# A change to a kernel

A Trainium2 kernel in Tile for eight cores. Each change is traced through the code before it is run; then its result is given, and at the end why.

## The inputs

From the reference program:

~~~python
kernel_name = 'mk_adj_resnorm_d4_adj_r2_b09a2d'
~~~

The reference program's inputs, by name, type and shape, before any split over the cores:

~~~text
x: bfloat16 [1354, 128]
adj: bfloat16 [1354, 1354]
L0_gnn_Wq: bfloat16 [1024, 128]
L0_gnn_Wk: bfloat16 [1024, 128]
L0_gnn_Wv: bfloat16 [1024, 128]
L0_gnn_Wo: bfloat16 [128, 1024]
L1_gnn_W: bfloat16 [128, 128]
L1_gnn_b: bfloat16 [128]
L2_gnn_kernel: bfloat16 [128, 128]
L2_gnn_bias: bfloat16 [128]
L3_gnn_v_node_feats: bfloat16 [4096, 128]
L3_gnn_uv_W1: bfloat16 [128, 128]
L3_gnn_uv_b1: bfloat16 [128]
L3_gnn_uv_W2: bfloat16 [128, 128]
L3_gnn_uv_b2: bfloat16 [128]
L3_gnn_uv_W3: bfloat16 [128, 128]
L3_gnn_uv_b3: bfloat16 [128]
L3_gnn_vu_W1: bfloat16 [128, 128]
L3_gnn_vu_b1: bfloat16 [128]
L3_gnn_vu_W2: bfloat16 [128, 128]
L3_gnn_vu_b2: bfloat16 [128]
L3_gnn_vu_W3: bfloat16 [128, 128]
L3_gnn_vu_b3: bfloat16 [128]
~~~

## The kernel

This version passes the check below.

~~~python
from contextlib import ExitStack, nullcontext
import math
import numpy as np
import ml_dtypes
import concourse.bass as bass
from concourse import mybir
from concourse.kernels.custom_comms import mesh
BF = mybir.dt.bfloat16
F32 = mybir.dt.float32
ACT = mybir.ActivationFunctionType
ALU = mybir.AluOpType
N, D, H, C = 1354, 128, 16, 8
L = 170
MP = 124
T = 11
GROUPS = [list(range(8))]
LIMIT = 64.0
SCALE = 128 ** -0.5
def input_shard_spec():
    return {}
def _consts():
    cb = np.zeros((128, 320), np.float32)
    cb[:, :128] = np.eye(128)
    cb[:, 128:256] = 1.0 / 128
    for p in range(128):
        for t in range(T):
            cb[p, 256 + t] = 1.0 if 11 * p + t < N else 0.0
        for i in range(16):
            cb[p, 272 + i] = 0.0 if (i % 2 == 1 and p >= 84 and (i // 2) % 4 < 3) else 1.0
        for v in range(4):
            cb[p, 288 + v] = 1.0 if (p // 8) % 4 == v else 0.0
        for r in range(8):
            cb[p, 304 + 2 * r] = 1.0 if r % 4 > 0 else 0.0
            cb[p, 305 + 2 * r] = 1.0 if r % 4 < 3 else 0.0
    cf = np.eye(128, dtype=np.float32) - 1.0 / 128
    return cb.astype(ml_dtypes.bfloat16), cf
def kernel(tc, ins, outs):
    nc = tc.nc
    out = outs[0]
    x, adj = ins["x"], ins["adj"]
    pid = nc.sync.partition_id()
    off = nc.sync.snap((pid * 677) // 4)
    base = nc.sync.snap((pid % 4) * 32)
    base_s = nc.scalar.snap((nc.scalar.partition_id() % 4) * 32)
    pid_v = nc.vector.partition_id()
    cb_np, cf_np = _consts()
    cbd = nc.inline_tensor(cb_np, name="cb")
    cfd = nc.inline_tensor(cf_np, name="cf")
    NCH = L * 128
    YS = (NCH + 16) * 8
    ybuf = nc.dram_tensor("ybuf", [3 * YS], BF)
    obuf = nc.dram_tensor("obuf", [(96 + NCH + 128) * 8], BF)
    def dr(t, offset, ap):
        return bass.AP(t, offset, ap)
    def sub(ap, offset, dims):
        return bass.AP(ap.tensor, ap.offset + offset, [ap.ap[0]] + dims)
    with (
        tc.sbuf_pool(name="const", bufs=1) as cp,
        tc.sbuf_pool(name="big", bufs=1) as big,
        ExitStack() as pe_order,
    ):
        cb = cp.tile([128, 320], BF, name="cb")
        cf = cp.tile([128, 128], F32, name="cf")
        ident = cb[:, 0:128]
        onesm = cb[:, 128:256]
        x2 = cp.tile([85, 2, 128], BF, name="x2")
        ar = cp.tile([85, 2, 1364], BF, name="ar")
        xT = cp.tile([128, L], BF, name="xT")
        wq = [cp.tile([128, 8, 128], BF, name=f"w{i}") for i in range(3)]
        wo = cp.tile([128, 1024], BF, name="wo")
        adjm = cp.tile([85, 16, L], BF, name="adjm")
        cbf = cp.tile([128, 64], F32, name="cbf")
        woT = cp.tile([128, 8, 128], BF, name="woT")
        dum = cp.tile([128, 1], F32, name="dum")
        zpad = cp.tile([16, 64], BF, name="zpad")
        warm = cp.tile([128, 128], BF, name="warm")
        ET = big.tile([128, 8, T, L], BF, name="ET")
        kT = [big.tile([128, T, MP], BF, name=f"kT{v}") for v in range(4)]
        kU = big.tile([128, T, MP], BF, name="kU")
        qT = big.tile([128, T * MP], BF, name="qT")
        Vx = big.tile([128, H, T, 32], BF, name="Vx")
        nc.vector.memset(zpad[:], 0.0)
        nc.gpsimd.dma_start(out=wq[2][:], in_=ins["L0_gnn_Wv"][:, :].rearrange("(p b) k -> p b k", b=8))
        nc.scalar.dma_start(out=cb[:], in_=cbd[:, :])
        nc.sync.dma_start(out=x2[:], in_=x[bass.ds(off, L), :].rearrange("(p s) d -> p s d", s=2))
        nc.sync.dma_start(out=ar[:, :, :N], in_=adj[bass.ds(off, L), :].rearrange("(p s) m -> p s m", s=2))
        nc.scalar.dma_start(out=wq[1][:], in_=ins["L0_gnn_Wk"][:, :].rearrange("(p b) k -> p b k", b=8))
        nc.scalar.dma_start(out=wq[0][:], in_=ins["L0_gnn_Wq"][:, :].rearrange("(p b) k -> p b k", b=8))
        nc.vector.memset(warm[:], 0.0)
        nc.vector.memset(ar[:, :, N:], 0.0)
        nc.gpsimd.memset(Vx[:].rearrange("p h t c -> p (h t c)").bitcast(F32), 0.0)
        nc.vector.tensor_copy(cbf[:], cb[:, 256:320])
        pe_order.enter_context(tc.manual_schedule(engines={mybir.EngineType.PE}))
        with (
            tc.psum_pool(name="psS", bufs=2) as psS,
            tc.psum_pool(name="psA", bufs=2) as psA,
        ):
            with tc.sbuf_pool(name="pro", bufs=1) as pro:
                pw = psA.tile([128, 512], F32, name="A")
                for _ in range(36):
                    nc.tensor.matmul(pw[:, :128], warm[:], warm[:], start=True, stop=True)
                nc.gpsimd.dma_start(out=dr(ybuf, NCH * 8, [[YS, 3], [64, 2], [1, 64]]), in_=zpad[:6])
                wT = [pro.tile([128, 1024], BF, name=f"wT{i}") for i in range(3)]
                def wtrans(i):
                    for h_, pool, nm, cpy in ((0, psS, "S", nc.vector.tensor_copy), (1, psA, "A", nc.scalar.copy)):
                        pt = pool.tile([128, 4, 128], BF, name=nm)
                        for b in range(4):
                            nc.tensor.transpose(pt[:, b, :], wq[i][:, 4 * h_ + b, :], ident)
                        cpy(wT[i][:].rearrange("k (j b) -> k b j", b=8)[:, 4 * h_:4 * h_ + 4], pt[:])
                def proj(i, q):
                    Y = (big if i == 2 else pro).tile([85, 2, 1024], BF, name=f"Y{i}")
                    for s_ in range(2):
                        for hlf in range(2):
                            ps = psA.tile([128, 512], F32, name="A")
                            nc.tensor.matmul(ps[:85, :], xT[:, 85 * s_:85 * s_ + 85], wT[i][:, 512 * hlf:512 * hlf + 512], start=True, stop=True)
                            (nc.scalar.copy if hlf else nc.vector.tensor_copy)(Y[:, s_, 512 * hlf:512 * hlf + 512], ps[:85, :])
                    q.dma_start(out=dr(ybuf, i * YS, [[1024, 85], [85 * 1024, 2], [1, 1024]]), in_=Y[:])
                def chunks(i, q, b_):
                    c_ = big.tile([MP, H, 88], BF, name=f"cc{i}")
                    q.dma_start(out=c_[:], in_=dr(ybuf, b_ * 8 + i * YS, [[88, MP], [N * 8, H], [1, 88]]))
                    return c_
                pt = psA.tile([128, 2, 128], BF, name="A")
                for s_ in range(2):
                    nc.tensor.transpose(pt[:, s_, :85], x2[:, s_, :], ident[:85, :85])
                nc.vector.tensor_copy(xT[:].rearrange("k (p s) -> k s p", s=2), pt[:, :, :85])
                wtrans(1)
                wtrans(0)
                proj(1, nc.sync)
                proj(0, nc.sync)
                kc = chunks(1, nc.sync, base)
                qc = chunks(0, nc.sync, base)
                wtrans(2)
                proj(2, nc.sync)
                vc = chunks(2, nc.sync, base)
                def flip(c_, dst):
                    c2 = pro.tile([MP, T, H, 8], BF, name="c2", bufs=2)
                    cv = c_[:].rearrange("p h (t c) -> p t h c", c=8)
                    for t0, nt, cpy in ((0, 6, nc.vector.tensor_copy), (6, 5, nc.scalar.copy)):
                        nc.vector.tensor_copy(c2[:, t0:t0 + nt], cv[:, t0:t0 + nt])
                        p_ = psA.tile([128, 6, 128], BF, name="A")
                        for j in range(nt):
                            nc.tensor.transpose(p_[:, j, :MP], c2[:, t0 + j].rearrange("p h c -> p (h c)"), ident[:MP, :MP])
                        cpy(dst[:, t0:t0 + nt], p_[:, :nt, :MP])
                Em = big.tile([128, T, L], BF, name="Em")
                def expo(t0, nt):
                    pt = psS.tile([128, 12, 2, 128], BF, name="S")
                    for t in range(t0, t0 + nt):
                        for s_ in range(2):
                            nc.tensor.transpose(pt[:MP, t, s_, :85], ar[:, s_, t::T][:, :MP], ident[:85, :85])
                    nc.scalar.activation(
                        Em[:MP, t0:t0 + nt, :].rearrange("p t (l s) -> p t l s", s=2),
                        pt[:MP, t0:t0 + nt, :, :85].rearrange("p t s l -> p t l s"), ACT.Exp, scale=2.0)
                expo(0, 6)
                flip(kc, kU)
                expo(6, 5)
                nc.vector.tensor_scalar(kT[0][:], kU[:], cbf[:, 32:33], None, ALU.mult)
                flip(qc, qT[:].rearrange("c (p t) -> c t p", t=T))
                lock = pro.tile([1, 8], BF, name="lock")
                landed = nc.gpsimd.tensor_copy(lock[:], qc[0:1, 0, 0:8])
                issue_q = tc.issue_after(landed.ins)
                with issue_q:
                  mesh.tile_mesh_allgather_device(
                      tc, ET[:MP].rearrange("p r t l -> p r (t l)"), Em[:MP].rearrange("p t l -> p (t l)"),
                      "R p f -> S p R f", replica_groups=GROUPS)
                for v in range(1, 4):
                    nc.vector.tensor_scalar(kT[v][:], kU[:], cbf[:, 32 + v:33 + v], None, ALU.mult)
                for g in range(4):
                    nc.vector.tensor_tensor(
                        Vx[:MP, g::4, :, 0:8],
                        vc[:, g::4, :].rearrange("p h (t c) -> p h t c", c=8),
                        cbf[:MP, :T].unsqueeze(1).unsqueeze(3).to_broadcast([MP, 4, T, 8]), ALU.mult)
                    nc.vector.tensor_copy(
                        Vx[:MP, g::4, :, 8], cbf[:MP, :T].unsqueeze(1).to_broadcast([MP, 4, T]))
            stat = big.tile([128, 4], BF, name="stat")
            safe = big.tile([1, 1], mybir.dt.int32, name="safe")
            gp = big
            Wall = cp.tile([128, 8, 128], BF, name="Wall")
            brow = cp.tile([1, 8, 128], BF, name="brow")
            onesr = cp.tile([1, L], BF, name="onesr")
            gate = kT[3][:, 0, 0:8]
            nc.gpsimd.tensor_copy(Wall[:, :, 0], gate)
            nc.gpsimd.tensor_copy(brow[:, :, 0], gate[0:1, :])
            nc.gpsimd.tensor_copy(wo[:, 0:8], gate)
            nc.gpsimd.tensor_copy(cf[:, 0:8], gate)
            nc.gpsimd.memset(onesr[:], 1.0)
            nc.sync.dma_start(out=wo[:], in_=ins["L0_gnn_Wo"][:, :])
            nc.sync.dma_start(out=cf[:], in_=cfd[:, :])
            wnames = ["L1_gnn_W", "L2_gnn_kernel"] + [f"L3_gnn_{d}_W{i}" for d in ("uv", "vu") for i in (1, 2, 3)]
            bnames = ["L1_gnn_b", "L2_gnn_bias"] + [f"L3_gnn_{d}_b{i}" for d in ("uv", "vu") for i in (1, 2, 3)]
            W = {}
            for i, nm in enumerate(wnames):
                W[nm] = Wall[:, i, :]
                nc.sync.dma_start(out=Wall[:, i, :], in_=ins[nm][:, :])
            for i, nm in enumerate(bnames):
                nc.sync.dma_start(out=brow[:, i, :], in_=ins[nm][:].unsqueeze(0))
            nc.sync.dma_start(out=dr(obuf, 0, [[48, 16], [1, 48]]), in_=zpad[:, :48])
            nc.sync.dma_start(out=dr(obuf, (96 + H * N) * 8, [[64, 16], [1, 64]]), in_=zpad[:, :64])
            epsc = cp.tile([128, 1], F32, name="epsc")
            halfW = cp.tile([128, 128], BF, name="halfW")
            nc.gpsimd.memset(epsc[:], 1e-5)
            nc.gpsimd.tensor_scalar(halfW[:], W["L1_gnn_W"], 0.5, None, ALU.mult)
            with tc.sbuf_pool(name="att", bufs=4) as att, nullcontext():
                pend = []
                step = [0]
                bg = []
                cur = [None]
                bg_ok = [0]
                def prep_w():
                    hold = []
                    parts = []
                    for b0 in range(0, 8, 2):
                        def tr(b0=b0):
                            if not hold:
                                hold.append(psA.tile([128, 8, 128], BF, name="A"))
                            for b in (b0, b0 + 1):
                                nc.tensor.transpose(hold[0][:, b, :], wo[:, 128 * b:128 * b + 128], ident)
                            if b0 == 6:
                                nc.vector.tensor_copy(woT[:], hold[0][:])
                        parts.append(tr)
                    bg.append(parts)
                def prep_adj(i0):
                    hold = []
                    parts = []
                    for i in range(i0, i0 + 4):
                        def tr(i=i):
                            if not hold:
                                hold.append(psA.tile([85, 4, 2, 128], BF, name="A"))
                            pt = hold[0]
                            o = (677 * (i // 2)) // 4 + 85 * (i % 2)
                            for s_ in range(2):
                                nc.tensor.transpose(pt[:, i - i0, s_, :85], ar[:, s_, o:o + 85], ident[:85, :85])
                            if i == i0 + 3:
                                nc.vector.tensor_tensor(
                                    adjm[:, i0:i0 + 4, :].rearrange("p t (l s) -> p t s l", s=2), pt[:, :, :, :85],
                                    cbf[:85, 16 + i0:20 + i0].unsqueeze(2).unsqueeze(3).to_broadcast([85, 4, 2, 85]), ALU.mult)
                        parts.append(tr)
                    bg.append(parts)
                def later(d, f):
                    pend.append((step[0] + d, f))
                def tick():
                    step[0] += 1
                    due = [e for e in pend if e[0] <= step[0]]
                    pend[:] = [e for e in pend if e[0] > step[0]]
                    for _, f in due:
                        f()
                    bg_ok[0] += 1
                    if bg and bg_ok[0] in (11, 26, 41) and step[0] > 45:
                        for k_, f in enumerate(bg.pop(0)):
                            later(k_ + 1, f)
                def stats():
                    nc.gpsimd.memset(stat[:], 0.0)
                    for j, c_ in ((0, qc), (1, kc)):
                        n2 = big.tile([MP, H * T, 8], BF, name=f"n2{j}")
                        nc.gpsimd.tensor_copy(n2[:, 0:8, 0], cur[0][:, 0, 0:8])
                        cv = c_[:].rearrange("p h (t c) -> p (h t) c", c=8)
                        nc.gpsimd.tensor_tensor(n2[:], cv, cv, ALU.mult)
                        for w_ in (4, 2, 1):
                            nc.gpsimd.tensor_tensor(n2[:, :, :w_], n2[:, :, :w_], n2[:, :, w_:2 * w_], ALU.add)
                        def top(j=j, n2=n2):
                            nc.vector.tensor_copy(stat[:MP, j:j + 1], cur[0][:, 0, 0:1])
                            nc.vector.reduce_max(stat[:MP, j:j + 1], n2[:, :, 0], mybir.AxisListType.X)
                        later(28 + 8 * j, top)
                    amx = big.tile([85, 4], F32, name="amx")
                    def part(j):
                        nc.vector.tensor_copy(amx[:, j:j + 1], cur[0][0:85, 0, 0:1])
                        nc.vector.tensor_reduce(
                            amx[:, j:j + 1], ar[:, j // 2, 682 * (j % 2):682 * (j % 2) + 682], mybir.AxisListType.X, ALU.max,
                            apply_absolute_value=True)
                    def share():
                        nc.vector.reduce_max(stat[:85, 2:3], amx[:], mybir.AxisListType.X)
                        stg = big.tile([128, 8, 4], BF, name="stg")
                        mesh.tile_mesh_allgather_device(tc, stg[:], stat[:], "R p f -> S p R f", replica_groups=GROUPS)
                        bg.append([lambda: bound(stg)])
                    for j in range(4):
                        later((1, 5, 32, 40)[j], lambda j=j: part(j))
                    later(46, share)
                def bound(stg):
                    stm = big.tile([128, 4], BF, name="stm")
                    nc.vector.reduce_max(stm[:], stg[:].rearrange("p r j -> p j r"), mybir.AxisListType.X)
                    ps = psA.tile([1, 3, 128], F32, name="A")
                    for j in range(3):
                        nc.tensor.matmul(ps[:, j, :], stm[:, j:j + 1], ident, start=True, stop=True)
                    b_ = gp.tile([1, 8], F32, name="b_")
                    nc.vector.reduce_max(b_[:, 0:3], ps[:], mybir.AxisListType.X)
                    nc.vector.tensor_tensor(b_[:, 3:4], b_[:, 0:1], b_[:, 1:2], ALU.mult)
                    nc.vector.tensor_scalar(b_[:, 4:5], b_[:, 2:3], -2.0, LIMIT, ALU.mult, ALU.add)
                    nc.vector.tensor_tensor(b_[:, 5:6], b_[:, 4:5], b_[:, 4:5], ALU.mult)
                    nc.vector.scalar_tensor_tensor(b_[:, 6:7], b_[:, 3:4], SCALE * SCALE, b_[:, 5:6], ALU.mult, ALU.is_le)
                    nc.vector.tensor_scalar(b_[:, 4:5], b_[:, 4:5], 0.0, None, ALU.is_ge)
                    nc.vector.tensor_tensor(safe[:], b_[:, 6:7], b_[:, 4:5], ALU.mult)
                prep_w()
                for i0 in range(0, 16, 4):
                    prep_adj(i0)
                for g in range(4):
                    if g == 1:
                        later(20, stats)
                    bg_ok[0] = 0
                    for R0, nR in ((0, 3), (5, 3), (3, 2)):
                        w = L * nR
                        rsl = slice(R0, R0 + nR)
                        rstep = 169 if nR == 3 else 170
                        accs = []
                        units = [(t, hh) for t in range(T) for hh in range(4)]
                        for c0 in range(0, 44, 3):
                            us = units[c0:c0 + 3]
                            nu = len(us)
                            S = psS.tile([128, 3, 512], F32, name="S")
                            for j, (t, hh) in enumerate(us):
                                qq = qT[32 * hh:32 * hh + 32, :]
                                nc.tensor.matmul(
                                    S[:MP, j, :w], kT[g][32 * hh:32 * hh + 32, t, :],
                                    sub(qq, (677 * R0) // 4, [[rstep, nR], [1, L]]), start=True, stop=True)
                            P = att.tile([MP, 3, w], BF, name="P", bufs=12)
                            P2 = att.tile([MP, 3, w], BF, name="P2", bufs=7)
                            cur[0] = P2
                            nc.scalar.activation(P[:, :nu, :], S[:MP, :nu, :w], ACT.Exp, scale=SCALE)
                            for jj, (t, hh) in enumerate(us):
                                nc.vector.tensor_tensor(
                                    P2[:, jj, :].rearrange("p (r l) -> p r l", l=L),
                                    P[:, jj, :].rearrange("p (r l) -> p r l", l=L),
                                    ET[:MP, rsl, t, :], ALU.mult)
                            def pv(us=us, P2=P2, accs=accs, w=w, g=g):
                                if not accs:
                                    accs.append(psA.tile([128, 512], F32, name="A"))
                                acc = accs[0]
                                for j, (t, hh) in enumerate(us):
                                    nc.tensor.matmul(
                                        acc[32 * hh:32 * hh + 32, :w], Vx[:MP, 4 * hh + g, t, :], P2[:, j, :],
                                        start=(t == 0), stop=(t == T - 1))
                            n_ = step[0]
                            later(max(4, math.ceil(7.5 + 0.76 * n_) - n_), pv)
                            tick()
                        n0, lo, np_ = {0: (0, 0, 127), 5: (847, 1, 127), 3: (507, 0, 85)}[R0]
                        OT = att.tile([128, 508], BF, name="OT", bufs=3)
                        if nR == 3:
                            nc.gpsimd.memset(OT[:, 507:508], 1.0)
                        def ev(accs=accs, OT=OT, nR=nR, lo=lo):
                            lw = 169 if nR == 3 else L
                            nc.vector.tensor_copy(
                                OT[:, :lw * nR].rearrange("c (r l) -> c r l", l=lw),
                                accs[0][:, :L * nR].rearrange("c (r l) -> c r l", l=L)[:, :, lo:lo + lw])
                        def flipO(OT=OT, np_=np_, g=g, n0=n0, nR=nR):
                            pm = psA.tile([128, 4, 4, 32], BF, name="A")
                            for j in range(4):
                                nc.tensor.transpose(
                                    pm[:np_, j].rearrange("p a b -> p (a b)"), OT[:, j:4 * np_:4], ident)
                            Og = att.tile([128, 4, 4, 8], BF, name="Og", bufs=3)
                            rec = att.tile([128, 4, 4], F32, name="rec", bufs=3)
                            nc.vector.reciprocal(rec[:np_], pm[:np_, :, :, 8])
                            nc.vector.tensor_tensor(
                                Og[:np_].rearrange("p h t c -> p t h c"), pm[:np_, :, :, 0:8],
                                rec[:np_].unsqueeze(3).to_broadcast([np_, 4, 4, 8]), ALU.mult)
                            pieces = ((0, 0, 126, 4), (0, 126, 1, 3)) if nR == 3 else ((0, 0, 43, 4), (1, 43, 42, 4))
                            for q, p0, pn_, nt in pieces:
                                (nc.sync, nc.scalar if g == 3 else nc.sync)[q].dma_start(
                                    out=dr(obuf, (96 + g * N + n0 + 4 * p0) * 8, [[32, pn_], [4 * N * 8, 4], [1, 8 * nt]]),
                                    in_=Og[p0:p0 + pn_, :, 0:nt].rearrange("p h t c -> p h (t c)"))
                        d_ = 3 if step[0] > 20 else 7
                        later(d_, ev)
                        later(d_ + (3 if nR == 3 else 2), flipO)
                for _ in range(12):
                    tick()
        ok = nc.values_load(safe[0:1, 0:1], min_val=0, max_val=1, skip_runtime_bounds_check_because="a product of two comparison results, 0 or 1")
        with tc.If(ok == 0):
            with (
                tc.sbuf_pool(name="slow", bufs=1) as sl,
                tc.psum_pool(name="slp", bufs=1) as sp,
                tc.For_i(0, H, 1) as h,
            ):
                hT = []
                for c_ in (kc, qc):
                    p_ = sp.tile([8, 12, 128], BF, name="f")
                    for t in range(T):
                        nc.tensor.transpose(p_[:, t, :MP], c_[:, bass.ds(h, 1), 8 * t:8 * t + 8].rearrange("p o c -> p (o c)"), ident[:MP, :MP])
                    d_ = sl.tile([8, T * MP], BF, name=f"h{len(hT)}")
                    nc.vector.tensor_copy(d_[:].rearrange("c (p t) -> c t p", t=T), p_[:, :T, :MP])
                    hT.append(d_)
                vh = sl.tile([MP, T, 32], BF, name="vh")
                nc.vector.tensor_copy(vh[:], Vx[:MP, bass.ds(h, 1), :, :].rearrange("p o t c -> p (o t) c"))
                with tc.For_i(0, T, 1) as i:
                    ad = sl.tile([MP, T * MP], BF, name="ad")
                    nc.vector.memset(ad[:, N:], -1e30)
                    nc.sync.dma_start(out=ad[:, :N], in_=adj[bass.ds(i * 123, MP), :])
                    nc.vector.tensor_scalar(ad[:], ad[:], 2.0, None, ALU.mult)
                    qn = sl.tile([8, MP], BF, name="qn")
                    nc.vector.tensor_copy(qn[:], hT[1][:, bass.ds(i * 123, MP)])
                    S = sp.tile([128, 3, 512], F32, name="S")
                    kv = hT[0][:].rearrange("c (p t) -> c t p", t=T)
                    E = sl.tile([MP, T, MP], F32, name="E")
                    for b in range(3):
                        nt = min(4, T - 4 * b)
                        o_ = S[:MP, b, :MP * nt].rearrange("n (t p) -> n t p", p=MP)
                        nc.tensor.matmul(o_, qn[:], kv[:, 4 * b:4 * b + nt, :], start=True, stop=True)
                        nc.vector.scalar_tensor_tensor(
                            E[:, 4 * b:4 * b + nt, :], o_, SCALE,
                            ad[:].rearrange("n (p t) -> n t p", t=T)[:, 4 * b:4 * b + nt, :], ALU.mult, ALU.add)
                    mx = sl.tile([MP, 1], F32, name="mx")
                    nc.vector.tensor_reduce(mx[:], E[:], mybir.AxisListType.XY, ALU.max, negate=True)
                    Pb = sl.tile([MP, T, MP], BF, name="Pb")
                    nc.scalar.activation(Pb[:], E[:], ACT.Exp, bias=mx[:])
                    p_ = sp.tile([128, 12, 128], BF, name="t")
                    for t in range(T):
                        nc.tensor.transpose(p_[:MP, t, :MP], Pb[:, t, :], ident[:MP, :MP])
                    PT = sl.tile([MP, T, MP], BF, name="PT")
                    nc.vector.tensor_copy(PT[:], p_[:MP, :T, :MP])
                    O = sp.tile([128, 32], F32, name="O")
                    for t in range(T):
                        nc.tensor.matmul(O[:MP], PT[:, t, :], vh[:, t, :], start=(t == 0), stop=(t == T - 1))
                    nc.vector.reciprocal(mx[:], O[:MP, 8:9])
                    ob = sl.tile([MP, 8], BF, name="ob")
                    nc.vector.tensor_scalar(ob[:], O[:MP, 0:8], mx[:], None, ALU.mult)
                    nc.sync.dma_start(out=obuf[bass.ds((i * 123 + h * N + 96) * 8, MP * 8)].rearrange("(p c) -> p c", c=8), in_=ob[:])
        with (
            tc.sbuf_pool(name="tail", bufs=2) as tl,
            tc.psum_pool(name="psN", bufs=1) as psN,
            tc.psum_pool(name="psT", bufs=2) as psT,
        ):
            def dmy(n):
                pw = psN.tile([128, 128], F32, name="V")
                for _ in range(n):
                    nc.tensor.matmul(pw[:], warm[:], warm[:], start=True, stop=True)
            Or0 = tl.tile([128, 1024], BF, name="Or0")
            Or1 = tl.tile([42, 1024], BF, name="Or1")
            nc.sync.dma_start(out=Or0[:], in_=dr(obuf, 768 - base * 8, [[1024, 128], [1, 1024]]))
            nc.scalar.dma_start(out=Or1[:], in_=dr(obuf, 768 - base_s * 8 + 128 * 1024, [[1024, 42], [1, 1024]]))
            OTr = tl.tile([128, 8, L], BF, name="OTr")
            dmy(44)
            pt = [psN.tile([128, 4, 256], BF, name=f"N{q_}") for q_ in range(2)]
            for jb in range(8):
                nc.tensor.transpose(pt[jb // 4][:, jb % 4, 0:128], Or0[:, 128 * jb:128 * jb + 128], ident)
            for jb in range(8):
                nc.tensor.transpose(pt[jb // 4][:, jb % 4, 128:170], Or1[:, 128 * jb:128 * jb + 128], ident[:42, :42])
                if jb % 4 == 3:
                    (nc.scalar.copy if jb == 3 else nc.vector.tensor_copy)(OTr[:, jb - 3:jb + 1], pt[jb // 4][:, :, :L])
            nc.scalar.activation(dum[:], OTr[:, 0, 0:1], ACT.Sqrt, bias=epsc[:], scale=0.0)
            py = psT.tile([128, 176], F32, name="T")
            for jb in range(8):
                nc.tensor.matmul(py[:, :L], woT[:, jb, :], OTr[:, jb, :], start=(jb == 0), stop=(jb == 7))
            dmy(16)
            edge = tl.tile([128, 2], BF, name="edge", bufs=1)
            edges = tl.tile([128, 8, 2], BF, name="edges", bufs=1)
            nc.vector.tensor_copy(edge[:], py[:, 0:L:L - 1])
            mesh.tile_mesh_allgather_device(tc, edges[:], edge[:], "R p f -> S p R f", replica_groups=GROUPS)
            zt = tl.tile([128, L], F32, name="zt")
            nc.vector.tensor_tensor(zt[:], py[:, :L], xT[:], ALU.add)
            emask = tl.tile([128, 2], F32, name="emask", bufs=1)
            nc.vector.tensor_copy(emask[:], cbf[:, bass.ds(48 + 2 * pid_v, 2)])
            prv = edges[:].rearrange("p r f -> p (r f)")[:, bass.ds(nc.vector.snap(((pid_v + 7) % 8) * 2 + 1), 1)]
            nxt = edges[:].rearrange("p r f -> p (r f)")[:, bass.ds(nc.vector.snap(((pid_v + 1) % 8) * 2), 1)]
            nc.vector.scalar_tensor_tensor(zt[:, 0:1], prv, emask[:, 0:1], zt[:, 0:1], ALU.mult, ALU.add)
            nc.vector.scalar_tensor_tensor(zt[:, L - 1:L], nxt, emask[:, 1:2], zt[:, L - 1:L], ALU.mult, ALU.add)
            def nat(rhs, *aT):
                pn = [psN.tile([85, 128], F32, name=f"N{s_}") for s_ in range(2)]
                for s_ in range(2):
                    for i, a in enumerate(aT):
                        nc.tensor.matmul(pn[s_][:], a[:, 85 * s_:85 * s_ + 85], rhs,
                                         start=(i == 0), stop=(i == len(aT) - 1))
                return pn
            def gather(send, j=None, n=28):
                ps = None if j is None else biased(j)
                X = tl.tile([85, 8, 2, 128], BF, name="X")
                mesh.tile_mesh_allgather_device(
                    tc, X[:].rearrange("p r s d -> p r (s d)"), send[:].rearrange("p s d -> p (s d)"),
                    "R p f -> S p R f", replica_groups=GROUPS)
                dmy(n)
                return X, ps
            def evac_send(pn):
                send = tl.tile([85, 2, 128], BF, name="send")
                nc.scalar.copy(send[:, 0], pn[0][:])
                nc.vector.tensor_copy(send[:, 1], pn[1][:])
                return send
            def biased(j, name="T"):
                ps = psT.tile([128, 176], F32, name=name)
                nc.tensor.matmul(ps[:, :L], brow[:, j, :], onesr[:], start=True, stop=False)
                return ps
            def adjmm(X, j):
                X, ps = X
                for i in range(16):
                    nc.tensor.matmul(ps[:, :L], X[:, i // 2, i % 2, :], adjm[:, i, :], start=False, stop=(i == 15))
                return ps
            def lin(pss, Wt, *rhs):
                for i, a in enumerate(rhs):
                    for ps in pss:
                        nc.tensor.matmul(ps[:, :L], Wt, a[:, :L], start=False, stop=(i == len(rhs) - 1))
                return pss
            def silu2(ps):
                th = tl.tile([128, L], F32, name="th")
                u = tl.tile([128, L], F32, name="u")
                nc.scalar.activation(th[:], ps[:, :L], ACT.Tanh, scale=0.5)
                nc.vector.tensor_copy(u[:], ps[:, :L])
                return th, u
            def leaky(ps, ps2):
                r_ = tl.tile([128, L], BF, name="lr")
                l_ = tl.tile([128, L], BF, name="ll")
                nc.scalar.activation(r_[:], ps[:, :L], ACT.Relu, scale=0.99)
                nc.vector.tensor_scalar(l_[:], ps2[:, :L], 0.01, None, ALU.mult)
                return r_, l_
            def ln_send(zt, rhs, j=None, last=False):
                pc = psT.tile([128, 176], F32, name="T")
                nc.tensor.matmul(pc[:, :L], cf[:], zt[:], start=True, stop=True)
                dmy(4)
                sq = tl.tile([128, L], BF, name="sq")
                zb = tl.tile([128, L], BF, name="zb")
                nc.scalar.activation(sq[:], pc[:, :L], ACT.Square)
                nc.vector.tensor_copy(zb[:], pc[:, :L])
                pvn = psN.tile([85, 2], F32, name="N2")
                for s_ in range(2):
                    nc.tensor.matmul(pvn[:, s_:s_ + 1], sq[:, 85 * s_:85 * s_ + 85], onesm[:, 0:1], start=True, stop=True)
                pn = nat(rhs, zb)
                rs = tl.tile([85, 2], F32, name="rs")
                nc.scalar.activation(rs[:], pvn[:], ACT.Sqrt, bias=epsc[:85])
                nc.vector.reciprocal(rs[:], rs[:])
                send = tl.tile([85, 2, 128], BF, name="send")
                nc.scalar.activation(send[:, 0], pn[0][:], ACT.Copy, scale=rs[:, 0:1])
                nc.vector.tensor_scalar(send[:, 1], pn[1][:], rs[:, 1:2], None, ALU.mult)
                if last:
                    return gather(send, n=0)[0], None
                pv_ = psT.tile([128, 176], F32, name="T")
                nc.tensor.matmul(pv_[:, :L], onesm[:], sq[:], start=True, stop=True)
                X = gather(send, j, 18)
                rb = tl.tile([128, L], F32, name="rb")
                nc.scalar.activation(rb[:], pv_[:, :L], ACT.Sqrt, bias=epsc[:])
                rb2 = tl.tile([128, L], F32, name="rb2")
                nc.vector.reciprocal(rb2[:], rb[:])
                xr = tl.tile([128, L], F32, name="xres")
                nc.vector.tensor_tensor(xr[:], pc[:, :L], rb2[:], ALU.mult)
                return X, xr, rb
            X, xr, rb = ln_send(zt, W["L1_gnn_W"], 0)
            nc.scalar.activation(dum[:], rb[:, 0:1], ACT.Tanh)
            th, u = silu2(adjmm(X, 0))
            dmy(10)
            s = tl.tile([128, L], BF, name="s")
            nc.vector.scalar_tensor_tensor(s[:], th[:], 1.0, u[:], ALU.add, ALU.mult)
            X = gather(evac_send(nat(halfW[:], s)), 0)
            th, u = silu2(adjmm(X, 0))
            dmy(16)
            nc.scalar.activation(dum[:], th[:, 0:1], ACT.Sqrt, bias=epsc[:], scale=0.0)
            zt = tl.tile([128, L], F32, name="zt")
            nc.vector.scalar_tensor_tensor(zt[:], th[:], 1.0, u[:], ALU.add, ALU.mult)
            nc.vector.scalar_tensor_tensor(zt[:], zt[:], 0.5, xr[:], ALU.mult, ALU.add)
            X, xr, _ = ln_send(zt, W["L2_gnn_kernel"], 1)
            ps = adjmm(X, 1)
            dmy(5)
            zt = tl.tile([128, L], F32, name="zt")
            nc.vector.scalar_tensor_tensor(zt[:], ps[:, :L], 0.0, xr[:], ALU.max, ALU.add)
            X, x3, _ = ln_send(zt, W["L3_gnn_uv_W1"], 2)
            x3k = tl.tile([128, L], F32, name="x3k", bufs=1)
            nc.gpsimd.tensor_copy(x3k[:], x3[:])
            for rd in range(5):
                d, nd, bo = ("uv", "vu", 2) if rd % 2 == 0 else ("vu", "uv", 5)
                ps = adjmm(X, bo)
                nxt = [biased(bo + 1, "T"), biased(bo + 1, "U")]
                dmy(4)
                lin(nxt, W[f"L3_gnn_{d}_W2"], *leaky(ps, ps))
                ps = nxt
                nxt = [biased(bo + 2, "T"), biased(bo + 2, "U")]
                dmy(4)
                lin(nxt, W[f"L3_gnn_{d}_W3"], *leaky(*ps))
                ps = nxt
                if rd < 4:
                    dmy(6)
                    X = gather(evac_send(nat(W[f"L3_gnn_{nd}_W1"], *leaky(*ps))), 7 - bo)
                else:
                    dmy(8)
                    r_ = tl.tile([128, L], F32, name="th")
                    zt = tl.tile([128, L], F32, name="zt")
                    nc.scalar.activation(r_[:], ps[0][:, :L], ACT.Relu, scale=0.99)
                    nc.vector.scalar_tensor_tensor(zt[:], ps[1][:, :L], 0.01, x3k[:], ALU.mult, ALU.add)
                    nc.vector.tensor_tensor(zt[:], zt[:], r_[:], ALU.add)
            X, _ = ln_send(zt, ident, last=True)
            oap = out[:, :]
            for i, (s_, a_) in enumerate(((0, 0), (1, 0), (0, 1), (1, 1))):
                n_ = 85 - s_
                eng = (nc.sync, nc.scalar)[i % 2]
                eng.dma_start(
                    out=bass.AP(oap.tensor, oap.offset + (677 * a_ + 85 * s_) * 128, [[128, n_], [169 * 128, 4], [1, 128]]),
                    in_=X[:n_, 4 * a_:4 * a_ + 4, s_, :])
            for a_ in range(2):
                r0 = 677 * a_ + 676
                (nc.sync, nc.scalar)[a_].dma_start(out=out[r0:r0 + 1, :], in_=X[84:85, 4 * a_ + 3, 1, :])
~~~

## The check

Each version is built for the chip and then run in the instruction-level simulator with its race detector on. The run must end, and the outputs must be finite and agree with the reference within bounds. A version can fail by a data race, a semaphore race, a deadlock, NaN or inf, wrong values, a read of memory that it has not written, or a refusal by the build. The simulator fills memory that was never written with NaN and refuses most reads of bytes that still belong to an earlier tile. Tile gives a tile its slot at its first write; tiles of one tag take their slots in the order in which the code first writes them, while other ready work may be reordered; a deadlock over slots is found when the kernel is built.

## Change 1, to the kernel above

~~~diff
--- before.py
+++ after.py
@@ -197,7 +197,9 @@
             nc.sync.dma_start(out=dr(obuf, (96 + H * N) * 8, [[64, 16], [1, 64]]), in_=zpad[:, :64])
             epsc = cp.tile([128, 1], F32, name="epsc")
             halfW = cp.tile([128, 128], BF, name="halfW")
+            cfh = cp.tile([128, 128], F32, name="cfh")
             nc.gpsimd.memset(epsc[:], 1e-5)
+            nc.gpsimd.tensor_scalar(cfh[:], cf[:], 0.5, None, ALU.mult)
             nc.gpsimd.tensor_scalar(halfW[:], W["L1_gnn_W"], 0.5, None, ALU.mult)
             with tc.sbuf_pool(name="att", bufs=4) as att, nullcontext():
                 pend = []
@@ -433,7 +435,7 @@
                 if jb % 4 == 3:
                     (nc.scalar.copy if jb == 3 else nc.vector.tensor_copy)(OTr[:, jb - 3:jb + 1], pt[jb // 4][:, :, :L])
             nc.scalar.activation(dum[:], OTr[:, 0, 0:1], ACT.Sqrt, bias=epsc[:], scale=0.0)
-            py = psT.tile([128, 176], F32, name="T")
+            py = psT.tile([128, 512], F32, name="T")
             for jb in range(8):
                 nc.tensor.matmul(py[:, :L], woT[:, jb, :], OTr[:, jb, :], start=(jb == 0), stop=(jb == 7))
             dmy(16)
@@ -449,125 +451,137 @@
             nxt = edges[:].rearrange("p r f -> p (r f)")[:, bass.ds(nc.vector.snap(((pid_v + 1) % 8) * 2), 1)]
             nc.vector.scalar_tensor_tensor(zt[:, 0:1], prv, emask[:, 0:1], zt[:, 0:1], ALU.mult, ALU.add)
             nc.vector.scalar_tensor_tensor(zt[:, L - 1:L], nxt, emask[:, 1:2], zt[:, L - 1:L], ALU.mult, ALU.add)
-            def nat(rhs, *aT):
+            HL = 85
+            def pair(nm, dt):
+                return [tl.tile([128, HL], dt, name=f"{nm}{h}") for h in range(2)]
+            def banks():
+                return [psT.tile([128, 512], F32, name=nm)[:, :HL] for nm in "TU"]
+            def nat(rhs, a):
                 pn = [psN.tile([85, 128], F32, name=f"N{s_}") for s_ in range(2)]
                 for s_ in range(2):
-                    for i, a in enumerate(aT):
-                        nc.tensor.matmul(pn[s_][:], a[:, 85 * s_:85 * s_ + 85], rhs,
-                                         start=(i == 0), stop=(i == len(aT) - 1))
+                    nc.tensor.matmul(pn[s_][:], a[s_][:], rhs, start=True, stop=True)
                 return pn
+            def biased(j):
+                pss = banks()
+                for ps in pss:
+                    nc.tensor.matmul(ps, brow[:, j, :], onesr[:, :HL], start=True, stop=False)
+                return pss
             def gather(send, j=None, n=28):
-                ps = None if j is None else biased(j)
+                pss = None if j is None else biased(j)
                 X = tl.tile([85, 8, 2, 128], BF, name="X")
                 mesh.tile_mesh_allgather_device(
                     tc, X[:].rearrange("p r s d -> p r (s d)"), send[:].rearrange("p s d -> p (s d)"),
                     "R p f -> S p R f", replica_groups=GROUPS)
-                dmy(n)
-                return X, ps
+                if n:
+                    dmy(n)
+                return X, pss
             def evac_send(pn):
                 send = tl.tile([85, 2, 128], BF, name="send")
                 nc.scalar.copy(send[:, 0], pn[0][:])
                 nc.vector.tensor_copy(send[:, 1], pn[1][:])
                 return send
-            def biased(j, name="T"):
-                ps = psT.tile([128, 176], F32, name=name)
-                nc.tensor.matmul(ps[:, :L], brow[:, j, :], onesr[:], start=True, stop=False)
-                return ps
-            def adjmm(X, j):
-                X, ps = X
-                for i in range(16):
-                    nc.tensor.matmul(ps[:, :L], X[:, i // 2, i % 2, :], adjm[:, i, :], start=False, stop=(i == 15))
-                return ps
-            def lin(pss, Wt, *rhs):
-                for i, a in enumerate(rhs):
-                    for ps in pss:
-                        nc.tensor.matmul(ps[:, :L], Wt, a[:, :L], start=False, stop=(i == len(rhs) - 1))
+            def adjmm(X):
+                X, pss = X
+                for h in range(2):
+                    for i in range(16):
+                        nc.tensor.matmul(pss[h], X[:, i // 2, i % 2, :], adjm[:, i, HL * h:HL * h + HL], start=False, stop=(i == 15))
                 return pss
-            def silu2(ps):
-                th = tl.tile([128, L], F32, name="th")
-                u = tl.tile([128, L], F32, name="u")
-                nc.scalar.activation(th[:], ps[:, :L], ACT.Tanh, scale=0.5)
-                nc.vector.tensor_copy(u[:], ps[:, :L])
-                return th, u
-            def leaky(ps, ps2):
-                r_ = tl.tile([128, L], BF, name="lr")
-                l_ = tl.tile([128, L], BF, name="ll")
-                nc.scalar.activation(r_[:], ps[:, :L], ACT.Relu, scale=0.99)
-                nc.vector.tensor_scalar(l_[:], ps2[:, :L], 0.01, None, ALU.mult)
-                return r_, l_
-            def ln_send(zt, rhs, j=None, last=False):
-                pc = psT.tile([128, 176], F32, name="T")
-                nc.tensor.matmul(pc[:, :L], cf[:], zt[:], start=True, stop=True)
+            def lin(pss, Wt, a):
+                for h in range(2):
+                    nc.tensor.matmul(pss[h], Wt, a[h][:], start=False, stop=True)
+                return pss
+            def silu2(pss, dt):
+                th, s = pair("th", F32), pair("s" if dt == BF else "z", dt)
+                for h in range(2):
+                    nc.scalar.activation(th[h][:], pss[h], ACT.Tanh, scale=0.5)
+                for h in range(2):
+                    nc.vector.scalar_tensor_tensor(s[h][:], th[h][:], 1.0, pss[h], ALU.add, ALU.mult)
+                return s, th
+            def leaky(pss, dt=BF):
+                a = pair("lk" if dt == BF else "z", dt)
+                nc.scalar.activation(a[0][:], pss[0], ACT.Prelu, alpha=0.01)
+                nc.vector.scalar_tensor_tensor(a[1][:], pss[1], 0.01, pss[1], ALU.mult, ALU.max)
+                return a
+            def centre():
+                pc = banks()
+                def add(m, a, last):
+                    for h in range(2):
+                        nc.tensor.matmul(pc[h], m, a[h], start=(not started), stop=last)
+                    started.append(1)
+                started = []
+                return pc, add
+            def ln_send(pc, rhs, j=None, last=False):
+                sq, zb = pair("sq", BF), pair("zb", BF)
                 dmy(4)
-                sq = tl.tile([128, L], BF, name="sq")
-                zb = tl.tile([128, L], BF, name="zb")
-                nc.scalar.activation(sq[:], pc[:, :L], ACT.Square)
-                nc.vector.tensor_copy(zb[:], pc[:, :L])
-                pvn = psN.tile([85, 2], F32, name="N2")
+                for h in range(2):
+                    nc.scalar.activation(sq[h][:], pc[h], ACT.Square)
+                    nc.vector.tensor_copy(zb[1 - h][:], pc[1 - h])
+                pv = psN.tile([128, 512], F32, name="N2")
                 for s_ in range(2):
-                    nc.tensor.matmul(pvn[:, s_:s_ + 1], sq[:, 85 * s_:85 * s_ + 85], onesm[:, 0:1], start=True, stop=True)
+                    nc.tensor.matmul(pv[:85, 256 + s_:257 + s_], sq[s_][:], onesm[:, 0:1], start=True, stop=True)
                 pn = nat(rhs, zb)
                 rs = tl.tile([85, 2], F32, name="rs")
-                nc.scalar.activation(rs[:], pvn[:], ACT.Sqrt, bias=epsc[:85])
+                nc.scalar.activation(rs[:], pv[:85, 256:258], ACT.Sqrt, bias=epsc[:85])
                 nc.vector.reciprocal(rs[:], rs[:])
                 send = tl.tile([85, 2, 128], BF, name="send")
                 nc.scalar.activation(send[:, 0], pn[0][:], ACT.Copy, scale=rs[:, 0:1])
                 nc.vector.tensor_scalar(send[:, 1], pn[1][:], rs[:, 1:2], None, ALU.mult)
                 if last:
                     return gather(send, n=0)[0], None
-                pv_ = psT.tile([128, 176], F32, name="T")
-                nc.tensor.matmul(pv_[:, :L], onesm[:], sq[:], start=True, stop=True)
-                X = gather(send, j, 18)
+                for h in range(2):
+                    nc.tensor.matmul(pv[:, HL * h:HL * h + HL], onesm[:], sq[h][:], start=True, stop=True)
+                X = gather(send, j)
                 rb = tl.tile([128, L], F32, name="rb")
-                nc.scalar.activation(rb[:], pv_[:, :L], ACT.Sqrt, bias=epsc[:])
+                nc.scalar.activation(rb[:], pv[:, :L], ACT.Sqrt, bias=epsc[:])
                 rb2 = tl.tile([128, L], F32, name="rb2")
                 nc.vector.reciprocal(rb2[:], rb[:])
-                xr = tl.tile([128, L], F32, name="xres")
-                nc.vector.tensor_tensor(xr[:], pc[:, :L], rb2[:], ALU.mult)
-                return X, xr, rb
-            X, xr, rb = ln_send(zt, W["L1_gnn_W"], 0)
+                xr = tl.tile([128, 2, HL], F32, name="xres")
+                for h in range(2):
+                    nc.vector.tensor_tensor(xr[:, h], pc[h], rb2[:, HL * h:HL * h + HL], ALU.mult)
+                return X, [xr[:, h] for h in range(2)], rb
+            pc, add = centre()
+            add(cf[:], [zt[:, :HL], zt[:, HL:]], True)
+            X, xr, rb = ln_send(pc, W["L1_gnn_W"], 0)
             nc.scalar.activation(dum[:], rb[:, 0:1], ACT.Tanh)
-            th, u = silu2(adjmm(X, 0))
-            dmy(10)
-            s = tl.tile([128, L], BF, name="s")
-            nc.vector.scalar_tensor_tensor(s[:], th[:], 1.0, u[:], ALU.add, ALU.mult)
+            pss = adjmm(X)
+            pc, add = centre()
+            add(cf[:], xr, False)
+            s, _ = silu2(pss, BF)
+            dmy(4)
             X = gather(evac_send(nat(halfW[:], s)), 0)
-            th, u = silu2(adjmm(X, 0))
-            dmy(16)
-            nc.scalar.activation(dum[:], th[:, 0:1], ACT.Sqrt, bias=epsc[:], scale=0.0)
-            zt = tl.tile([128, L], F32, name="zt")
-            nc.vector.scalar_tensor_tensor(zt[:], th[:], 1.0, u[:], ALU.add, ALU.mult)
-            nc.vector.scalar_tensor_tensor(zt[:], zt[:], 0.5, xr[:], ALU.mult, ALU.add)
-            X, xr, _ = ln_send(zt, W["L2_gnn_kernel"], 1)
-            ps = adjmm(X, 1)
-            dmy(5)
-            zt = tl.tile([128, L], F32, name="zt")
-            nc.vector.scalar_tensor_tensor(zt[:], ps[:, :L], 0.0, xr[:], ALU.max, ALU.add)
-            X, x3, _ = ln_send(zt, W["L3_gnn_uv_W1"], 2)
-            x3k = tl.tile([128, L], F32, name="x3k", bufs=1)
-            nc.gpsimd.tensor_copy(x3k[:], x3[:])
+            pss = adjmm(X)
+            dmy(8)
+            s, th = silu2(pss, F32)
+            nc.scalar.activation(dum[:], th[1][:, 0:1], ACT.Sqrt, bias=epsc[:], scale=0.0)
+            add(cfh[:], [a[:] for a in s], True)
+            X, xr, _ = ln_send(pc, W["L2_gnn_kernel"], 1)
+            pss = adjmm(X)
+            pc, add = centre()
+            add(cf[:], xr, False)
+            s = pair("z", F32)
+            nc.scalar.activation(s[0][:], pss[0], ACT.Relu)
+            nc.vector.tensor_scalar(s[1][:], pss[1], 0.0, None, ALU.max)
+            add(cf[:], [a[:] for a in s], True)
+            X, x3, _ = ln_send(pc, W["L3_gnn_uv_W1"], 2)
             for rd in range(5):
                 d, nd, bo = ("uv", "vu", 2) if rd % 2 == 0 else ("vu", "uv", 5)
-                ps = adjmm(X, bo)
-                nxt = [biased(bo + 1, "T"), biased(bo + 1, "U")]
+                pss = adjmm(X)
+                nxt = biased(bo + 1)
                 dmy(4)
-                lin(nxt, W[f"L3_gnn_{d}_W2"], *leaky(ps, ps))
-                ps = nxt
-                nxt = [biased(bo + 2, "T"), biased(bo + 2, "U")]
+                lin(nxt, W[f"L3_gnn_{d}_W2"], leaky(pss))
+                pss = nxt
+                nxt = biased(bo + 2)
                 dmy(4)
-                lin(nxt, W[f"L3_gnn_{d}_W3"], *leaky(*ps))
-                ps = nxt
+                lin(nxt, W[f"L3_gnn_{d}_W3"], leaky(pss))
+                pss = nxt
                 if rd < 4:
-                    dmy(6)
-                    X = gather(evac_send(nat(W[f"L3_gnn_{nd}_W1"], *leaky(*ps))), 7 - bo)
+                    dmy(4)
+                    X = gather(evac_send(nat(W[f"L3_gnn_{nd}_W1"], leaky(pss))), 7 - bo)
                 else:
-                    dmy(8)
-                    r_ = tl.tile([128, L], F32, name="th")
-                    zt = tl.tile([128, L], F32, name="zt")
-                    nc.scalar.activation(r_[:], ps[0][:, :L], ACT.Relu, scale=0.99)
-                    nc.vector.scalar_tensor_tensor(zt[:], ps[1][:, :L], 0.01, x3k[:], ALU.mult, ALU.add)
-                    nc.vector.tensor_tensor(zt[:], zt[:], r_[:], ALU.add)
-            X, _ = ln_send(zt, ident, last=True)
+                    pc, add = centre()
+                    add(cf[:], x3, False)
+                    add(cf[:], [a[:] for a in leaky(pss, F32)], True)
+            X, _ = ln_send(pc, ident, last=True)
             oap = out[:, :]
             for i, (s_, a_) in enumerate(((0, 0), (1, 0), (0, 1), (1, 1))):
                 n_ = 85 - s_
~~~

### Trace

1. Hunks, in diff order.
 - Constants: new `cfh` [128,128] F32 in `cp` (512 B per partition), written by GpSimd from `cf`, before `halfW`.
 - `py` becomes [128,512] F32 under tag "T".
 - Helpers: `pair` (two [128,85] tiles in `tl`) and `banks` (one [128,512] tile on "T" and one on "U", cut to 85 columns). `nat`, `biased`, `gather`, `adjmm` and `lin` work on column halves.
 - `silu2` loses `u` and reads `pss` directly. `leaky` becomes a Prelu on half 0 and a `scalar_tensor_tensor` on half 1.
 - `centre` accumulates the residual sum in PSUM. `ln_send` takes `pc`; `pvn` and `pv_` merge into `pv` on tag "N2". `xres` is [128,2,85].
 - Main sequence: `zt` sums after the first and `x3k` are removed, replaced by `add(...)`.

2. `cfh`: `nc.gpsimd.tensor_scalar(cfh[:], cf[:], 0.5, ...)` reads `cf`. The earlier writers are `nc.gpsimd.tensor_copy(cf[:, 0:8], gate)` and `nc.sync.dma_start(out=cf[:], in_=cfd[:, :])`; both precede it in the code, so the read depends on the DMA. All operands are SBUF, which is legal for GpSimd. Its first reader is `add(cfh[:], ...)` in the tail. Closed.

3. PSUM capacity. `psT` has bufs=2 and tags T, U: 4 banks. `psN` has bufs=1 and tags V, N0, N1, N2: 4 banks. The total is 8 of 8. A [128,512] F32 tile is 2048 B, exactly one bank, and 176 columns had padded to one bank already. `pt` on N0/N1 is 4*256*2 = 2048 B. It fits.

4. Do the T slots lock up? First writes on T in code order, with slots:
 - `py` slot 0; L1 `pc` slot 1; bias A slot 0 (`py` was last read by the `edge` copy and the `zt` add).
 - second `pc` slot 1: needs the `xr` multiplies that read the first `pc`. `add(cf[:], xr, False)` itself needs `xr`, so no new cycle.
 - bias B slot 0: needs `silu2` to have read bias A; `nat(halfW[:], s)` comes earlier on PE and already needs that result.
 - L2 bias slot 0 after the second `silu2`; third `pc` slot 1 after the second `xr`; L3 bias slot 0 after the relu reads.
 
 Round 0: `adjmm` on slot 0, `biased(bo+1)` slot 1 (third `pc` freed once `x3` exists), `biased(bo+2)` slot 0 (freed by `leaky(pss)`, which the preceding `lin` consumes), the gather's bias slot 1. A middle round swaps parity. Round 4: `centre()` takes the slot of the `bo+1` bias, whose `leaky` is done. U runs the same without `py`. Every needed release comes from an instruction issued before the waiting matmul, so no cycle.

5. Accumulation flags. `start=(not started)` with `started.append(1)` after the `h` loop: call 1 gives start=True for both halves, call 2 gives False for both. `started = []` runs before `add` can be called. Between the two calls other groups run, in bias banks, N0/N1 and V. Could one clear the bits of `pc`? The Trainium skill's PSUM page gives the cleared region as one 2 KiB bank times the quadrants written; `pc[0]` and `pc[1]` each own a bank. The partial sums survive.

6. `pv` on N2: matmuls into `pv[:85, 256]` and `257` have start=True and stop=True, ACT reads `pv[:85, 256:258]`, then PE writes columns 0:85 and 85:170 in the same bank. Each is a single-matmul group and clearing bits leaves data in place. The PE writes against the ACT read share one tile's bank, so Tile orders them. The next `ln_send` rewrites N2 only after `rb` has been read. No race.

7. Arithmetic. After the second `silu2`, s = (tanh(x/2)+1)*x, so `cfh` times s equals C times silu(x); with C times `xr` this equals the old `cf` times (0.5*s + xr). L2 adds C*relu + C*`xr`; the last round adds C*leaky + C*`x3`. `nat` with half `s_` gives the same 85 rows as the old column slice. `adjm[:, i, 85h:85h+85]` for h = 0, 1 covers 0:170. The factor and halves agree.

8. `tl` lifetimes, bufs=2. "xres" has three tiles: L1, L2, `x3`. The third reuses L1's slot, read last by the add before the second `silu2`. The last `ln_send` returns before making another, and `x3` stands until round 4. "z" has three uses (second `silu2`, relu, final leaky), each consumed by an `add`. "lk" pairs are consumed at once. No slot problem; sizes are a few hundred bytes each.

9. DVE operands in the new code, taken one by one.
 - `silu2`: `scalar_tensor_tensor(s[h][:], th[h][:], 1.0, pss[h], ...)`: `th` is SBUF, `pss` is PSUM. One PSUM input, legal.
 - `xr`: `pc[h]` PSUM, `rb2` SBUF. Legal.
 - relu, half 1: `tensor_scalar(s[1][:], pss[1], ...)`. One input.
 - `leaky`, half 1: `scalar_tensor_tensor(a[1][:], pss[1], 0.01, pss[1], ALU.mult, ALU.max)`. Both tensor inputs are `pss[1]`, from `banks()`, i.e. `psT`, a PSUM pool. Is that allowed? The Trainium skill's PSUM page says a VectorE instruction may take at most one tensor input from PSUM and that trn2 reads a second as zeros with no error. Scalars by pointer are exempt, but this is a tensor operand, so the exemption does not apply.
 
 The rule is broken on the first call, round 0, and on all 15 calls. On the chip, half 1 would become max(0.01x, 0), so positive values would shrink a hundredfold and negative ones become 0. The removed `leaky` used one PSUM input per instruction.

10. Remaining: Prelu with `alpha=0.01` is described by the skill as an activation whose slope for one side is `alpha`; PSUM input is legal for ScalarE. F32 matmuls keep both operands F32 (`cf` with `xr` or "z"). `onesr[:, :HL]` lies within [1,170]. The `dmy(n)` guard only skips n=0.

11. Weighing. Slots, accumulation, lifetimes and arithmetic close. The one fault is the two-PSUM-input `scalar_tensor_tensor` in `leaky`, present on every schedule. It breaks an operand rule, so a refusal at build is the likeliest first failure. If the builder lets it through, the outcome depends on whether the simulator models the zero read (wrong values) or reads both operands (a pass). The forecast is a build refusal.

Verdict before the run: the build refuses it (chance of passing: 36 in 100).

### Result

The version was refused by the build.

~~~text
AssertionError: scalar_tensor_tensor: in0 and in1 cannot both be in PSUM; an instruction reads at most one non-scalar input from PSUM (copy one to SBUF first)
~~~

## Trying a fix

Step 9 found it: in `leaky`, `scalar_tensor_tensor(a[1][:], pss[1], 0.01, pss[1], ...)` gives `pss[1]` as the message's `in0` and `in1`, both in PSUM. One must come from SBUF; forming the 0.01 product there keeps half 1 on VectorE.

~~~diff
--- before.py
+++ after.py
@@ -501,5 +501,7 @@
                 a = pair("lk" if dt == BF else "z", dt)
                 nc.scalar.activation(a[0][:], pss[0], ACT.Prelu, alpha=0.01)
-                nc.vector.scalar_tensor_tensor(a[1][:], pss[1], 0.01, pss[1], ALU.mult, ALU.max)
+                lo = tl.tile([128, HL], F32, name="lo")
+                nc.vector.tensor_scalar(lo[:], pss[1], 0.01, None, ALU.mult)
+                nc.vector.tensor_tensor(a[1][:], lo[:], pss[1], ALU.max)
                 return a
             def centre():
~~~

Each new instruction reads one PSUM tensor, and max(0.01x, x) is unchanged. `lo` adds two slots of 340 bytes per partition, each read by the next instruction, so space and slots hold. The other new VectorE lines have at most one PSUM input. The refusal came during tracing and may have hidden a later one; `Prelu` with its `alpha`, and the column halves under the race detector, remain untested. A pass is likelier than not. Chance of passing: 77 in 100.

The patched version stopped with an error in the simulator.

~~~text
concourse.bass_interp.WorkerFailure: Worker process crashed during simulation: 1 (exit code 1), 2 (exit code 1), 3 (exit code 1), 4 (exit code 1), 6 (exit code 1), 7 (exit code 1), 8 (exit code 1)
Worker 1 raised NotImplementedError: the simulator doesn't model ACTIVATE function Prelu
(The other workers' errors are in this exception's `raised`, and on stderr.)
~~~

### A second try, on top of the first

The first fault is gone: the build accepted the patched `leaky`, and the run shows another one that it hid. Worker 1's `NotImplementedError` names ACTIVATE function Prelu; the message gives no other worker's error. The change brought in one such call, `nc.scalar.activation(a[0][:], pss[0], ACT.Prelu, alpha=0.01)`, which `leaky` issues for half 0 three times a round in five rounds. The check cannot evaluate it, so half 0 needs the same function from modelled operations. For positive x, 0.99x + 0.01x is x; for negative x, 0 + 0.01x is 0.01x. The removed code already ran `ACT.Relu` with `scale=0.99` on a PSUM input, and a `scalar_tensor_tensor` that added 0.01 times a PSUM tensor to an SBUF one. Both on half 0 restore the slope, and ScalarE still takes part in that half.

~~~diff
--- before.py
+++ after.py
@@ -500,5 +500,7 @@
             def leaky(pss, dt=BF):
                 a = pair("lk" if dt == BF else "z", dt)
-                nc.scalar.activation(a[0][:], pss[0], ACT.Prelu, alpha=0.01)
+                hi = tl.tile([128, HL], F32, name="hi")
+                nc.scalar.activation(hi[:], pss[0], ACT.Relu, scale=0.99)
+                nc.vector.scalar_tensor_tensor(a[0][:], pss[0], 0.01, hi[:], ALU.mult, ALU.add)
                 lo = tl.tile([128, HL], F32, name="lo")
                 nc.vector.tensor_scalar(lo[:], pss[1], 0.01, None, ALU.mult)
~~~

Every form in `leaky` now has one PSUM tensor input, and no Prelu call is left. Half 0 gets 0.01x + relu(0.99x), rounded once to the output type. `hi` costs two slots of 340 bytes per partition and is read by the next VectorE instruction; the bank is freed after that read, before the next use of its slot. What remains is a race or a value error that the crash hid, though the trace closed accumulation, slots and halves. Chance of passing: 86 in 100.

The patched version passed the check.

The run confirms that the patched program builds and passes the check; it was not run on a chip. The patch cures the operand fault, and replaces Prelu with Relu and an add, which the simulator models. It gives up the single-instruction form of `leaky` on both halves, and half 0 now needs VectorE as well as ScalarE. No other printed line needs either repair. The two hunks passed together.

## Why change 1 failed

The deciding rule is on the Trainium skill's PSUM page: a VectorE instruction takes at most one tensor input from PSUM. The immediate constant does not count. The kernel before the change gave each VectorE instruction in `leaky` a single PSUM input and wrote its result to SBUF. The second fault follows a rule of the check alone: the simulator must model every activation function used, and the old `leaky` used only Relu.

On a chip. The build refuses this version, so no program exists and nothing reaches a chip.

The trace in hindsight. The forecast of a build refusal was right, and by the real cause. Step 9 decided it: it traced both inputs to `psT` and set aside the exemption for pointer scalars. Step 11 left open how the builder would treat the rule; the result settles that it refuses. Step 11 also named one fault, and the tries showed a second: step 10 weighed `Prelu` by what ScalarE allows, not by what the simulator models. The patched version keeps the `cfh` read, the shared `pv` bank, the accumulation in `centre` and the T and U slots, so its pass bears out steps 2, 4, 5 and 6 for the check. It drops `Prelu`, whose behaviour from PSUM was therefore never run.

To carry over. When a change fuses VectorE work on matmul results into one two-tensor instruction, trace each tensor input to its pool: two PSUM inputs are refused even when both are the same slice. When it also brings in a new activation function, ask whether the simulator models it.
